# A change to a kernel

A Trainium2 kernel in raw Bass. Each change is traced through the code before it is run; then its result is given, and at the end why.

## The inputs

From the reference program:

~~~python
kernel_name = 'mk_metaformer_d1_conv_nchw1024_d4a4d3'
~~~

The reference program's inputs, by name, type and shape:

~~~text
x: float32 [1, 1024, 64, 64]
L0_conv_log_A: float32 [64]
L0_conv_dt_w: float32 [1, 64]
L0_conv_dt_b: float32 [1]
L0_conv_ln_w: float32 [64, 64]
L0_conv_ln_b: float32 [64, 64]
L0_ffn_in_proj_w: float32 [4096, 1024]
L0_ffn_conv1d_w: float32 [2048, 1, 4]
L0_ffn_conv1d_bias: float32 [2048]
L0_ffn_x_proj_w: float32 [96, 2048]
L0_ffn_dt_proj_w: float32 [2048, 64]
L0_ffn_dt_proj_bias: float32 [2048]
L0_ffn_A_log: float32 [2048, 16]
L0_ffn_D: float32 [2048]
L0_ffn_conv1d_b_w: float32 [2048, 1, 4]
L0_ffn_conv1d_b_bias: float32 [2048]
L0_ffn_x_proj_b_w: float32 [96, 2048]
L0_ffn_dt_proj_b_w: float32 [2048, 64]
L0_ffn_dt_proj_b_bias: float32 [2048]
L0_ffn_A_b_log: float32 [2048, 16]
L0_ffn_D_b: float32 [2048]
L0_ffn_out_proj_w: float32 [1024, 2048]
~~~

## The kernel

This version passes the check below. Parts that the changes do not touch are left out, as marked.

~~~python
from contextlib import ExitStack
import concourse.bass as bass
from concourse import mybir
F32 = mybir.dt.float32
ALU = mybir.AluOpType
ACT = mybir.ActivationFunctionType
P = 128
C = 1024
HW = 4096
ROW = 64
NT = HW // P
KT = C // P
DI = 2048
DB = DI // P
NS = 16
R = 64
XO = R + 2 * NS
T = 512
NCH = HW // T
TB = T // P
TAPS = 4
HALO = TAPS - 1
# ... lines 23 to 34 stand in the diff
LOAD = 16
NPAR = NS + 5
RAISED, UPPER, BIAS_HIGH, BIAS_LOW1, ONE = range(NS, NPAR)
DT_MIN, DT_MAX = 1e-5, 1.0
def ds(start, n):
    return bass.ds(start, n)
def hold(eng, sem, value, passed):
    eng.wait_ge(sem, value)
    eng.sem_inc(passed, 1)
class Scope:
    def __init__(self, nc, stage):
        self.nc, self.stage, self.stack, self.sems = nc, stage, ExitStack(), []
    def __enter__(self):
        self.stack.__enter__()
        return self
    def __exit__(self, *a):
        self.stack.__exit__(*a)
        if self.sems:
            self.nc.clear_and_free_semaphores(self.sems)
            self.nc.all_engine_barrier()
    def sb(self, name, shape):
        return self.stack.enter_context(self.nc.sbuf_tensor(f"{self.stage}_{name}", shape, F32))
    def ps(self, name, shape):
        return self.stack.enter_context(self.nc.psum_tensor(f"{self.stage}_{name}", shape, F32))
    def sem(self, name):
        self.sems.append(self.nc.alloc_semaphore(f"{self.stage}_{name}"))
        return self.sems[-1]
    def block(self):
        return self.stack.enter_context(self.nc.Block())
def stage_channel_norm(nc, passed, xn, ident, mean_w, mean_ps, x_d):
    NX = 3
    FULL, LEFT = NT // NX, NT % NX
    with Scope(nc, "n1") as sc:
        xin = sc.sb("xin", [P, NX, KT, P])
        zero = sc.sb("zero", [P, 512])
        stats = sc.sb("stats", [P, NX, 2, 6])
        mv = sc.sb("mv", [P, NX, 2])
        std = sc.sb("std", [P, NX])
        rstd = sc.sb("rstd", [P, NX])
        xt = sc.ps("xt", [P, NX, C])
        const_ready, x_loaded = sc.sem("const_ready"), [sc.sem(f"x_loaded{i}") for i in range(NX)]
        transposed, var_ready, std_ready = sc.sem("transposed"), sc.sem("var_ready"), sc.sem("std_ready")
        inverted = sc.sem("inverted")
        chain, normalised = sc.sem("chain"), sc.sem("normalised")
        x_v = x_d.rearrange("(k p) t -> p k t", p=P)
        block = sc.block()
        @block.gpsimd
        def _(pool):
            nc.gpsimd.memset(ident[:], 0.0).then_inc(const_ready, 1)
            pool.wait_ge(const_ready, 1)
            nc.gpsimd.affine_select(out=ident[:], in_=ident[:], compare_op=ALU.not_equal, fill=1.0, base=0,
# ... lines 86 to 128 left out
        def _(dve):
            def statistics(j, i):
# ... lines 131 to 134 left out
                hold(dve, chain, j * (2 * NX) + i * 2 + 1, passed)
# ... lines 136 to 138 left out
            def normalise(j, i):
# ... lines 140 to 142 left out
                nc.vector.tensor_scalar(xn[:, ds(j * (NX * C) + i * C, C)], xt[:, i], mv[:, i, 0:1],
                                        rstd[:, i:i + 1], ALU.subtract, ALU.mult).then_inc(normalised, 1)
# ... lines 145 to 210 left out
def stage_channel_scan(nc, passed, xn, ident, rstd2, mv, x_d, lnw_d, lnb_d, dtw_d, dtb_d, loga_d):
    with Scope(nc, "n3") as sc:
# ... lines 213 to 225 left out
        sp_done, decay_done, scan_done = sc.sem("sp_done"), sc.sem("decay_done"), sc.sem("scan_done")
# ... lines 227 to 241 left out
        def _(pool):
            def scale(j):
                for s in range(2):
                    nc.gpsimd.tensor_tensor(xn[:, ds(j * (2 * C) + s * C, C)], xn[:, ds(j * (2 * C) + s * C, C)],
                                            rstd2[:], ALU.mult).then_inc(scaled, 1)
# ... lines 247 to 259 left out
        def _(dve):
# ... lines 261 to 266 left out
            nc.vector.tensor_scalar(row_w[:], row_w[:], dtw[:], None, ALU.mult).then_inc(setup, 1)
# ... lines 268 to 274 left out
            def scan(j):
                for s in range(2):
                    dve.wait_ge(decay_done, j * 2 + s + 3)
                    dve.wait_ge(added, j * 2 + s + 1)
                    nc.vector.tensor_tensor_scan(scanned[:, s], decay[:, s], xn[:, ds(j * (2 * C) + s * C, C)], 0.0,
                                                 ALU.mult, ALU.add).then_inc(scan_done, 1)
                for s in range(2):
                    dve.wait_ge(scan_done, j * 2 + s + 3)
# ... lines 283 to 285 left out
                for s in range(2):
                    hold(dve, added, j * 2 + s + 3, passed)
# ... lines 288 to 290 left out
                for s in range(2):
                    hold(dve, chain, j * 6 + s + 1, passed)
# ... lines 293 to 302 left out
        def _(act):
# ... lines 304 to 309 left out
            def step(j, after=True):
# ... lines 311 to 321 left out
                for s in range(2):
                    act.wait_ge(sp_done, j * 2 + s + 1)
                    act.wait_ge(scan_done, j * 2 + s + 1)
# ... lines 325 to 334 left out
            act.sem_inc(scan_done, 2)
# ... lines 336 to 363 left out
def stage_token_norm(nc, xn, ident, mv, hnT_d, x1T_d, x_pad_d):
    with Scope(nc, "n4") as sc:
# ... lines 366 to 368 left out
        zero = sc.sb("zero", [P, DB * NS])
# ... lines 370 to 388 left out
        def _(dve):
# ... lines 390 to 394 left out
            nc.vector.scalar_tensor_tensor(nmr[:], mv3[:, :, 0], -1.0, rstd[:], ALU.mult,
                                           ALU.mult).then_inc(stats_ready, 1)
# ... lines 397 to 402 left out
        def _(act):
# ... lines 404 to 406 left out
            with act.Fori(0, NT // 2) as j:
# ... lines 408 to 413 left out
                for s in range(2):
                    act.wait_ge(hn_t, j * 2 + s + 3)
                    act.wait_ge(hn_stored[s], (j + 1) * LOAD)
                    nc.scalar.activation(hn_out[:, s], hn_ps[:, s], ACT.Copy).then_inc(hn_copied, 1)
# ... lines 418 to 422 left out
                for s in range(2):
                    pe.wait_ge(x_moved, j * 2 + s + 1)
                    pe.wait_ge(x_copied, j * 2 + s + 1)
                    for k in range(KT):
                        last = nc.tensor.matmul(x_ps[:, s, k * P:(k + 1) * P], xs[:, s, k * P:(k + 1) * P], ident[:],
                                                is_transpose=True, start=(k % 4 == 0), stop=(k % 4 == 3))
                    last.then_inc(x_t, 1)
                    pe.wait_ge(normed, j * 2 + s + 1)
                    pe.wait_ge(hn_copied, j * 2 + s + 1)
                    for k in range(KT):
                        last = nc.tensor.matmul(hn_ps[:, s, k * P:(k + 1) * P], hn[:, s, k * P:(k + 1) * P], ident[:],
                                                is_transpose=True, start=(k % 4 == 0), stop=(k % 4 == 3))
                    last.then_inc(hn_t, 1)
        @block.sync
        def _(sp):
            for s in range(2):
                sp.sem_inc(hn_stored[s], LOAD)
                sp.sem_inc(x_stored[s], LOAD)
            sp.wait_ge(zero_ready, 1)
            for side in (0, HALO + HW):
                sp.dma_start(x_pad_d[:, side:side + HALO].rearrange("(b p) t -> p b t", p=P),
                             zero[:, 0:DB * HALO].rearrange("p (b t) -> p b t", t=HALO)).then_inc(zero_stored, LOAD)
            with sp.Fori(0, NT // 2) as j:
                for s in range(2):
                    sp.wait_ge(x_copied, j * 2 + s + 3)
                    sp.dma_start(x1_v[:, :, ds(j * (2 * P) + s * P, P)],
                                 x_out[:, s].rearrange("p (k t) -> p k t", t=P)).then_inc(x_stored[s], LOAD)
                    sp.wait_ge(hn_copied, j * 2 + s + 3)
                    sp.dma_start(hn_v[:, :, ds(j * (2 * P) + s * P, P)],
                                 hn_out[:, s].rearrange("p (k t) -> p k t", t=P)).then_inc(hn_stored[s], LOAD)
            sp.wait_ge(zero_stored, 2 * LOAD)
            for s in range(2):
                sp.wait_ge(x_stored[s], (NT // 2 + 1) * LOAD)
                sp.wait_ge(hn_stored[s], (NT // 2 + 1) * LOAD)
def stage_scan(nc, ident, hnT_d, winx_d, winz_d, wx_d, wdt_d, convp_d, par_d, skip_d,
               x_pad_d, xc_d, z_d, bc_d, yT_d):
    with Scope(nc, "scan") as sc:
        hn = sc.sb("hn", [P, KT, T])
        win = sc.sb("win", [P, 2, KT, P])
        diag = sc.sb("diag", [P, 2, TAPS, P])
        wx = sc.sb("wx", [P, 2, XO])
        x = sc.sb("x", [P, 2, T + HALO])
        xc_out = sc.sb("xc_out", [P, 2, T])
        z_out = sc.sb("z_out", [P, 2, T])
        proj = sc.sb("proj", [XO, T])
        bcast_b, bcast_c = sc.sb("bcast_b", [P, NS, T]), sc.sb("bcast_c", [P, NS, T])
        par, skip = sc.sb("par", [P, 2 * DB, 1 + NS]), sc.sb("skip", [P, 2 * DB])
        convp = sc.sb("convp", [P, 2 * DB, TAPS + 1])
        prm = sc.sb("prm", [P, 2 * DB, NPAR])
        wdt = sc.sb("wdt", [R, 2, P])
# ... lines 473 to 483 stand in the diff
        h = sc.ps("h", [P, 2, T])
        yT = sc.ps("yT", [P, TB, P])
        proj_ps = sc.ps("proj_ps", [P, T])
        dt_ps, in_ps = sc.ps("dt_ps", [P, T]), sc.ps("in_ps", [P, T])
        names = ("setup", "hn_loaded", "diag_done", "in_mm", "in_copied", "conv_mm", "xc_copied", "proj_mm",
                 "proj_copied", "bc_stored", "dt_mm", "dt_read", "v_done", "mag_done", "ln_done",
                 "delta_done", "par_loaded", "skip_loaded", "prm_step", "prm_shifted", "u_done", "du_done", "ud_done", "exp_done", "w_done",
                 "scan_done", "hc_done", "h_saved", "hc_used", "hp_done", "hp_used", "yT_copied", "stored", "passed",
                 "c_diag_done", "h_turn_mm", "h_turn_copied", "h_turned_used")
        S = {n: sc.sem(n) for n in names}
        b_loaded, c_loaded = [sc.sem(f"b_loaded{g}") for g in range(NG)], [sc.sem(f"c_loaded{g}") for g in range(NG)]
        a_in, p_in, win_in = ([sc.sem(f"{n}{s}") for s in range(2)] for n in ("a_in", "p_in", "win_in"))
        HALF = NCH * DB
        NU = 2 * HALF
        NA = 2
        NPL = 2
        SCR = 4 * NW - 3
        def back(i):
            return i % NU < HALF
        def direction(i):
            return 1 if back(i) else 0
        def block_of(i):
            return (0 if back(i) else DB) + i % DB
        def t0(chunk):
            return (NCH - 1 - chunk) * T if chunk < NCH else (chunk - NCH) * T
        def flip(b, ap):
# ... lines 510 to 517 stand in the diff
            return min(b + DB + 2, HALF) if back(b) else b + 1
        def state_of(b, n):
            i = block_of(b) * NS + n
            return state[:, i:i + 1]
        def decay(b, n):
            return prm[:, block_of(b), n:n + 1]
        NORMAL = dict(into=(0, 2), diag=1, copy=7, conv=5, xc=10, proj=11)
        EARLY = dict(into=(0, 2), diag=1, copy=5, conv=5, xc=8, proj=8)
        LATER = dict(into=(8, 10), diag=6, copy=11, conv=11, xc=12, proj=13)
        def inputs_of(b):
            if b == 0:
                return [(DB, EARLY), (DB + 1, LATER)]
            return [(b + DB + 1, NORMAL)] if b + DB + 1 < NU else []
        def in_steps_of(b):
# ... lines 532 to 538 stand in the diff
            return dict(mm=(8, 12), copy=(12, NS - 1), add=(12, NS - 1))
        SKIP, DT_AT = 11, 13
        def stores_of(b):
            return 1 + sum(2 if back(a) else 1 for a, _ in inputs_of(b)) + (0 if back(b) else 1)
        def stored_to(b):
            return (2 * DB + sum(stores_of(i) for i in range(b + 1))) * LOAD
        block = sc.block()
        @block.sync
        def _(sp):
            def load_win(i):
                src = winx_d if back(i) else winz_d
                sp.dma_start(win[:, i % 2], src[i % DB]).then_inc(win_in[i % 2], LOAD)
            def load_hn(chunk):
                sp.dma_start(hn[:], hnT_d.rearrange("(k p) t -> p k t", p=P)[:, :, ds(t0(chunk), T)]
                             ).then_inc(S["hn_loaded"], LOAD)
            def load_a(a):
                s, db, t = a % 2, a % DB, t0(a // DB)
                if back(a):
                    sp.dma_start(x[:, s, T:T + HALO],
                                 x_pad_d[ds(db * P, P), ds(t + HALO + T, HALO)]).then_inc(a_in[s], LOAD)
                else:
                    sp.dma_start(x[:, s], x_pad_d[ds(db * P, P), ds(t, T + HALO)]).then_inc(a_in[s], LOAD)
                sp.dma_start(wx[:, s], wx_d[direction(a)][db]).then_inc(a_in[s], LOAD)
            def load_p(b):
                sp.dma_start(wdt[:, b % 2], wdt_d[direction(b)][b % DB]).then_inc(p_in[b % 2], LOAD)
                sp.dma_start(xc[:, b % 2], xc_d[b % HALF]).then_inc(p_in[b % 2], LOAD)
            def store_bc(chunk):
                hold(sp, S["proj_copied"], chunk + 1, S["passed"])
                sp.dma_start(bc_d[chunk % NCH], proj[R:XO, :]).then_inc(S["bc_stored"], LOAD)
            def broadcast(chunk, c, g):
                b = chunk * DB - 1
                if chunk and c == 0:
                    hold(sp, S["w_done"], b * NS + g * G + G, S["passed"])
                elif chunk:
                    in_v, in_p = (sum(n < (g + 1) * G for n in ns) for ns in (VN, PN))
                    hold(sp, S["hc_done"], b * NV + in_v + 2, S["passed"])
                    hold(sp, S["hp_done"], b * NP + in_p + NP, S["passed"])
                dst, sem = ((bcast_b, b_loaded), (bcast_c, c_loaded))[c]
                k = chunk % NCH
                src = bc_d[k:k + 1, c * NS + g * G:c * NS + (g + 1) * G].rearrange("o n t -> (o n) t")
                sp.dma_start(dst[:, g * G:(g + 1) * G], src.partition_broadcast(P)).then_inc(sem[g], LOAD)
            def store_x(a):
                if back(a):
                    hold(sp, S["in_copied"], a + 3, S["passed"])
                    sp.dma_start(x_pad_d[ds(a % DB * P, P), ds(t0(a // DB) + HALO, T)],
                                 x[:, a % 2, 0:T]).then_inc(S["stored"], LOAD)
            def store_xc(a):
                hold(sp, S["xc_copied"], a + 3, S["passed"])
                sp.dma_start(xc_d[a % HALF], xc_out[:, a % 2]).then_inc(S["stored"], LOAD)
            def before_scan(a):
                store_x(a)
                store_xc(a)
                hold(sp, S["stored"], (a + 1) * 2 * LOAD, S["passed"])
                hold(sp, S["proj_mm"], a + 1, S["passed"])
                load_a(a + 2)
            def between():
# ... lines 595 to 599 left out
                hold(sp, S["bc_stored"], LOAD, S["passed"])
# ... lines 601 to 605 left out
            def unit(b):
                chunk, at = b // DB, b % DB
                more = b + DB < NU
                if at == 0 and b:
                    broadcast(chunk, 1, 2)
                    broadcast(chunk, 1, 3)
                if b + 2 < NU:
                    hold(sp, S["du_done"], b + 1, S["passed"])
                    load_p(b + 2)
                if at == DB - 1 and more:
                    store_bc(chunk + 1)
                hold(sp, S["yT_copied"], b + 1, S["passed"])
                sp.dma_start(yT_d[direction(b - 1)][(b - 1) % HALF + 1 if b else 0],
                             y_out[:, (b + 1) % 2]).then_inc(S["stored"], LOAD)
                if at == DB - 1 and more:
                    hold(sp, S["bc_stored"], (chunk + 2) * LOAD, S["passed"])
                    for g in range(2):
                        broadcast(chunk + 1, 0, g)
                    if not back(b):
                        hold(sp, S["in_mm"], b + 1, S["passed"])
                        load_hn(chunk + 1)
                    broadcast(chunk + 1, 0, 2)
                for a, _ in inputs_of(b):
                    store_x(a)
                    if back(a) and a % DB == DB - 1:
                        hold(sp, S["in_mm"], a + 1, S["passed"])
                        load_hn(a // DB + 1)
                if at == DB - 1 and more:
# ... lines 634 to 637 left out
                if at == DB - 1 and more:
                    broadcast(chunk + 1, 1, 1)
                if not back(b):
                    hold(sp, S["in_copied"], b + 3, S["passed"])
                    sp.dma_start(z_d[ds(at * P, P), ds(t0(chunk), T)], z_out[:, b % 2]).then_inc(S["stored"], LOAD)
                hold(sp, S["stored"], stored_to(b), S["passed"])
                for a, _ in inputs_of(b):
                    hold(sp, S["proj_mm"], a + 1, S["passed"])
                    if a + 2 < NU:
# ... lines 647 to 649 left out
                if HALF <= b + 2 < NU:
# ... lines 651 to 663 left out
            for j in range(DB // 2):
                for a in (j * 2, j * 2 + 1):
                    if a + 2 < DB:
                        hold(sp, S["in_mm"], a + 1, S["passed"])
# ... lines 668 to 671 left out
            for b in range(NU):
                unit(b)
            hold(sp, S["yT_copied"], NU + 1, S["passed"])
            sp.dma_start(yT_d[0][HALF], y_out[:, 1]).then_inc(S["stored"], LOAD)
            hold(sp, S["stored"], stored_to(NU - 1) + LOAD, S["passed"])
        @block.tensor
        def _(pe):
# ... lines 679 to 687 left out
            def convolution(s, rev, bank=dt_ps[:]):
                for i in range(TAPS):
                    at = HALO - i if rev else i
                    last = nc.tensor.matmul(bank, diag[:, s, i], x[:, s, at:at + T], start=(i == 0),
# ... lines 692 to 696 left out
            def turn(b, k):
                pe.wait_ge(S["scan_done"], b * NS + TN[k] + 1 + SCR)
                pe.wait_ge(S["in_copied"], (in_copies(b) if b or k else DB + 1) + 2)
                if b * NTN + k:
                    pe.wait_ge(S["h_turn_copied"], b * NTN + k)
                for tb in range(TB):
                    last = nc.tensor.matmul(in_ps[:, tb * P:(tb + 1) * P], h_slot(b, TN[k])[:, tb * P:(tb + 1) * P],
                                            ident[:], is_transpose=True, start=(tb == 0), stop=(tb == TB - 1))
                last.then_inc(S["h_turn_mm"], 1)
            def add_turned(b, k):
                pe.wait_ge(S["h_turn_copied"], b * NTN + k + 1)
                pe.wait_ge(S["c_diag_done"], b // DB * NTN + k + 1)
                for tb in range(TB):
                    last = nc.tensor.matmul(yT[:, tb], c_diag[:, k, tb], h_turned[:, tb * P:(tb + 1) * P],
                                            start=False, stop=False)
                last.then_inc(S["h_turned_used"], 1)
            def before_scan(j):
                for s in range(2):
                    pe.wait_ge(S["in_copied"], j * 2 + s + 1)
                    pe.wait_ge(win_in[s], (j + 1) * LOAD)
                    pe.wait_ge(S["hn_loaded"], LOAD)
                    in_proj(s, 0, KT, bank=h[:, s])
                for s in range(2):
                    pe.wait_ge(S["xc_copied"], j * 2 + s + 1)
                    pe.wait_ge(S["diag_done"], j * (2 * TAPS) + s * TAPS + TAPS)
                    pe.wait_ge(S["in_copied"], j * 2 + s + 3)
                    convolution(s, True, bank=da[:, s])
                for s in range(2):
                    pe.wait_ge(S["xc_copied"], j * 2 + s + 3)
                    pe.wait_ge(a_in[s], (j + 1) * (NA * LOAD))
                    project(j * 2 + s)
            def in_step(i, half, b):
                if half == 0:
                    pe.wait_ge(win_in[i % 2], (i // 2 + 1) * LOAD)
                    pe.wait_ge(S["hn_loaded"], (i // DB + 1) * LOAD)
                    pe.wait_ge(S["in_copied"], i + 2)
                    if b or i > DB:
                        pe.wait_ge(S["h_turn_copied"], b * NTN if b else 1)
                    in_proj(i % 2, 0, KT // 2)
                else:
                    in_proj(i % 2, KT // 2, KT)
            def conv_step(a, b):
                pe.wait_ge(S["dt_read"], min(b + 2, NU))
                pe.wait_ge(S["xc_copied"], a + 2)
                pe.wait_ge(S["diag_done"], a * TAPS + TAPS)
                if back(a):
                    pe.wait_ge(S["in_copied"], a + 3)
                else:
                    pe.wait_ge(a_in[a % 2], (a // 2 + 1) * (NA * LOAD))
                convolution(a % 2, back(a))
            def project_step(a):
                if a % DB == 0:
                    pe.wait_ge(S["proj_copied"], a // DB)
                pe.wait_ge(S["xc_copied"], a + 3)
                pe.wait_ge(a_in[a % 2], (a // 2 + 1) * (NA * LOAD))
                project(a)
# ... lines 753 to 760 stand in the diff
                                                    is_transpose=True, start=False, stop=False)
                        last.then_inc(S["hp_used"], 1)
                    early = b + 2 < NU and (b + 2) % DB
                    late = b == 0 or (b + 1) % DB == 0
                    if n == 0 and late and b + 1 < NU:
                        pe.wait_ge(S["dt_read"], b + 1)
                        if b:
                            pe.wait_ge(S["xc_copied"], min(b + DB + 1, NU) + 2)
                        dt_matmul(b + 1)
                    if n == DT_AT and early:
                        pe.wait_ge(S["dt_read"], b + 2)
                        pe.wait_ge(S["xc_copied"], min(b + DB + 2, NU) + 2)
                        dt_matmul(b + 2)
                    for i, when in in_steps_of(b):
                        if n in when["into"]:
                            in_step(i, when["into"].index(n), b)
                    for a, when in ins:
                        if n == when["conv"]:
                            conv_step(a, b)
                        if n == when["proj"]:
                            project_step(a)
                    turns = turn_steps(b)
                    for k in range(NTN):
                        if n == turns["add"][k] and n > turns["mm"][k]:
                            add_turned(b, k)
                        if n == turns["mm"][k]:
                            turn(b, k)
                    if n == SKIP:
                        pe.wait_ge(S["ud_done"], b + 3)
                        for tb in range(TB):
                            nc.tensor.matmul(yT[:, tb], ud[:, tb * P:(tb + 1) * P], ident[:],
                                             is_transpose=True, start=False, stop=False)
                    if n in VN:
                        i = VN.index(n)
                        pe.wait_ge(S["hc_done"], b * NV + i + 3)
                        if i == 0:
                            pe.wait_ge(S["yT_copied"], b + 1)
                        for tb in range(TB):
                            last = nc.tensor.matmul(yT[:, tb], hc_slot(b, n)[:, tb * P:(tb + 1) * P],
                                                    ident[:], is_transpose=True, start=(i == 0 and tb == 0),
                                                    stop=(i == NV - 1 and tb == TB - 1))
                        last.then_inc(S["hc_used"], 1)
            pe.sem_inc(S["hc_used"], NOUT)
            pe.sem_inc(S["hp_used"], NP)
            pe.sem_inc(S["conv_mm"], 2)
            pe.wait_ge(S["setup"], 2)
            for j in range(DB // 2):
                before_scan(j)
            dt_matmul(0)
            for b in range(NU):
                unit(b)
        @block.scalar
        def _(act):
# ... lines 814 to 827 left out
            def delta_step(b):
                act.wait_ge(S["ln_done"], b + 1)
                if b:
                    act.wait_ge(S["du_done"], b)
                nc.scalar.activation(delta[:, b % 2], v[:], ACT.Identity, bias=decay(b, BIAS_HIGH)
                                     ).then_inc(S["delta_done"], 1)
            def in_copy(i):
                act.wait_ge(S["in_mm"], i + 1)
                out = x[:, i % 2, 0:T] if back(i) else z_out[:, i % 2]
                nc.scalar.activation(out, in_ps[:], ACT.Copy).then_inc(S["in_copied"], 1)
            def xc_copy(s, db, bank=dt_ps[:]):
                nc.scalar.activation(xc_out[:, s], bank, ACT.Identity,
                                     bias=convp[:, ds(db, 1), TAPS:TAPS + 1].rearrange("p u k -> p (u k)")
                                     ).then_inc(S["xc_copied"], 1)
            def proj_copy(chunk):
                act.wait_ge(S["proj_mm"], (chunk + 1) * DB)
                if chunk:
                    act.wait_ge(S["bc_stored"], chunk * LOAD)
                    act.wait_ge(S["dt_mm"], chunk * DB)
                nc.scalar.activation(proj[:], proj_ps[0:XO, :], ACT.Copy).then_inc(S["proj_copied"], 1)
            def yT_copy(b):
                if b >= 1:
                    act.wait_ge(S["stored"], stored_to(b - 1))
                act.wait_ge(S["hc_used"], (b + 1) * NV + NOUT)
                nc.scalar.activation(y_out[:, b % 2], yT[:], ACT.Copy).then_inc(S["yT_copied"], 1)
            def turn_copy(b, k):
                act.wait_ge(S["h_turn_mm"], b * NTN + k + 1)
                if b * NTN + k:
                    act.wait_ge(S["h_turned_used"], b * NTN + k)
                nc.scalar.activation(h_turned[:], in_ps[:], ACT.Copy).then_inc(S["h_turn_copied"], 1)
            def diagonal(s, db):
                for i in range(TAPS):
                    nc.scalar.activation(diag[:, s, i], ident[:], ACT.Copy,
                                         scale=convp[:, ds(db, 1), i:i + 1].rearrange("p u k -> p (u k)")
                                         ).then_inc(S["diag_done"], 1)
            def save(b, n):
                act.wait_ge(S["scan_done"], b * NS + (n - 1 + SCR))
                unit_, n_ = (b, n - 2) if n >= 2 else (b - 1, NS - 2 + n)
                col = 0 if back(unit_) else T - 1
                nc.scalar.activation(state_of(unit_, n_), h_slot(unit_, n_)[:, col:col + 1],
                                     ACT.Copy).then_inc(S["h_saved"], 1)
            def before_scan(j):
                for s in range(2):
                    act.wait_ge(a_in[s], (j + 1) * (NA * LOAD))
                    act.wait_ge(S["conv_mm"], j * 2 + s + 1)
                    diagonal(s, j * 2 + s)
                    act.wait_ge(S["in_mm"], j * 2 + s + 1)
                    nc.scalar.activation(x[:, s, 0:T], h[:, s], ACT.Copy).then_inc(S["in_copied"], 1)
                for s in range(2):
                    act.wait_ge(S["conv_mm"], j * 2 + s + 3)
                    xc_copy(s, j * 2 + s, da[:, s])
            def unit(b):
                s, nxt, ins = b % 2, b + 1 < NU, inputs_of(b)
                for n in range(NS):
                    save(b, n)
                    if n == 0:
                        act.wait_ge(S["delta_done"], b + 1)
                    nc.scalar.activation(da[:, n % 2], delta[:, s], ACT.Exp,
                                         scale=decay(b, n)).then_inc(S["exp_done"], 1)
                    if n == 0 and b % DB == DB - 1 and nxt:
                        proj_copy(b // DB + 1)
                    for a, when in ins:
# ... lines 890 to 896 stand in the diff
                        dt_read(b + 1)
                    if nxt and n == (5 if late else 2):
                        clip_step(b + 1)
                    if nxt and n == (6 if late else 4):
                        exp_step(b + 1)
                    for i, when in in_steps_of(b):
                        if n == when["copy"]:
                            if back(i):
                                act.wait_ge(a_in[i % 2], (i // 2 + 1) * (NA * LOAD))
                            else:
                                act.wait_ge(S["stored"], stored_to(b - 2))
                            in_copy(i)
                    if nxt and n == (7 if late else 5):
# ... lines 910 to 920 stand in the diff
                            act.wait_ge(a_in[a % 2], (a // 2 + 1) * (NA * LOAD))
                            act.wait_ge(S["conv_mm"], a + 3)
                            xc_copy(a % 2, block_of(a))
                    for k in range(NTN):
                        if n == turn_steps(b)["copy"][k]:
                            turn_copy(b, k)
            act.sem_inc(S["in_copied"], 2)
            act.sem_inc(S["xc_copied"], 2)
            act.sem_inc(S["exp_done"], NS + 1)
            act.sem_inc(S["ud_done"], 2)
            nc.scalar.preload_act_table_set("natural_log_exp_and_others")
            act.wait_ge(S["setup"], 2)
            act.wait_ge(S["par_loaded"], 4 * LOAD)
            nc.scalar.activation(prm[:, :, 0:NS], par[:, :, 1:1 + NS], ACT.Exp).then_inc(S["prm_step"], 1)
            nc.scalar.activation(prm[:, :, BIAS_HIGH], par[:, :, 0], ACT.Relu).then_inc(S["prm_step"], 1)
            act.wait_ge(S["prm_step"], 2)
            nc.scalar.mul(prm[:, :, 0:NS], prm[:, :, 0:NS], -1.0).then_inc(S["prm_step"], 1)
            nc.scalar.activation(prm[:, :, ONE], prm[:, :, BIAS_HIGH], ACT.Exp, scale=-1.0
                                 ).then_inc(S["prm_step"], 1)
            act.wait_ge(S["prm_step"], 4)
            act.wait_ge(S["prm_shifted"], 3)
            with act.Fori(0, DB // 2) as j:
                before_scan(j)
            proj_copy(0)
            act.wait_ge(S["setup"], 3)
            dt_read(0)
            clip_step(0)
            exp_step(0)
            ln_step(0)
            delta_step(0)
            for b in range(NU):
                unit(b)
            yT_copy(NU - 1)
        @block.gpsimd
        def _(pool):
            def make_diagonal(b, k):
                n = TN[k]
                pool.wait_ge(c_loaded[n // G], (b // DB + 1) * LOAD)
                if b:
                    pool.wait_ge(S["h_turned_used"], (b - 1) * NTN + k + 1)
                nc.gpsimd.tensor_tensor(c_diag[:, k], bcast_c[:, n].rearrange("p (b t) -> p b t", t=P),
                                        ident[:].unsqueeze(1).to_broadcast([P, TB, P]), ALU.mult
                                        ).then_inc(S["c_diag_done"], 1)
# ... lines 964 to 1009 stand in the diff
            weigh_b(0, 0, single=True)
            weigh_b(0, 1)
            for b in range(NU):
                unit(b)
        @block.vector
        def _(dve):
            def scan(b, n):
# ... lines 1017 to 1050 stand in the diff
            dve.wait_ge(S["par_loaded"], 4 * LOAD)
            nc.vector.tensor_scalar(prm[:, :, RAISED], par[:, :, 0], -DT_MIN, None, ALU.add).then_inc(S["prm_shifted"], 1)
            nc.vector.tensor_scalar(prm[:, :, BIAS_LOW1], par[:, :, 0], 0.0, DT_MAX, ALU.min,
                                    ALU.add).then_inc(S["prm_shifted"], 1)
            nc.vector.memset(prm[:, :, UPPER], DT_MAX - DT_MIN).then_inc(S["prm_shifted"], 1)
            dve.wait_ge(S["setup"], 2)
            dve.wait_ge(S["proj_copied"], 1)
# ... lines 1058 to 1063 stand in the diff
        yg = sc.sb("yg", [P, 2, DB, T])
        NY = 4
        yf, yb = sc.sb("yf", [P, NY, T]), sc.sb("yb", [P, NY, T])
        z, sz = sc.sb("z", [P, NY, T]), sc.sb("sz", [P, NY, T])
        x1 = sc.sb("x1", [P, 2, T])
        o, test = sc.sb("o", [P, 2, T]), sc.sb("test", [P, 2, T])
        zero, one, minus = sc.sb("zero", [P, T]), sc.sb("one", [P, T]), sc.sb("minus", [P, T])
        yt_ps, o_ps = sc.ps("yt_ps", [P, 2, T]), sc.ps("o_ps", [P, 2, T])
        w_loaded, const_ready = [sc.sem(f"w_loaded{q}") for q in range(KT)], sc.sem("const_ready")
        y_loaded, x_loaded = [sc.sem(f"y_loaded{s}") for s in range(NY)], [sc.sem(f"x_loaded{s}") for s in range(2)]
        o_stored = [sc.sem(f"o_stored{s}") for s in range(2)]
        summed, silu_done, yt_done, gated = sc.sem("summed"), sc.sem("silu_done"), sc.sem("yt_done"), sc.sem("gated")
        o_mm, o_read, o_step, o_done = sc.sem("o_mm"), sc.sem("o_read"), sc.sem("o_step"), sc.sem("o_done")
        STEPS = 6
        block = sc.block()
        def slot(q, s):
            return q % 2 * 2 + s
        def y_loads(c, q):
            return c * (KT // 2 * 3 * LOAD) + (q // 2 + 1) * 3 * LOAD
        def chunks(eng, prepare, project, ahead=0):
            def step(c, g, q):
                q2 = q + ahead
                if q2 < KT:
                    prepare(c + 1, 1 - g, q2)
                elif not (isinstance(c, int) and c + 2 == NCH):
                    prepare(c + 2, g, q2 - KT)
                project(c, g, q)
            for q in range(KT):
                prepare(0, 0, q)
            for q in range(ahead):
                prepare(1, 1, q)
            with eng.Fori(0, NCH // 2 - 1) as i:
                for g in range(2):
                    for q in range(KT):
                        step(i * 2 + g, g, q)
            for q in range(KT):
                step(NCH - 2, 0, q)
            for q in range(KT):
                project(NCH - 1, 1, q)
        @block.sync
        def _(sp):
            sp.sem_inc(o_stored[0], LOAD)
            sp.sem_inc(o_stored[1], LOAD)
            def prepare(c, g, q):
                for s in range(2):
                    db, i = 2 * q + s, slot(q, s)
                    hold(sp, gated, c * DB + db + 1, passed)
                    sp.dma_start(yf[:, i], yf_d[ds(c * DB + db + 1, 1)].rearrange("o p t d -> (o p) (t d)")
                                 ).then_inc(y_loaded[i], LOAD)
                    sp.dma_start(yb[:, i], yb_d[ds((NCH - 1) * DB + db + 1 - c * DB, 1)]
# ... lines 1114 to 1118 left out
            def project(c, g, q):
                s = q % 2
                hold(sp, o_done, c * KT + q + 1, passed)
                sp.dma_start(x1[:, s], x1T_d[q * P:(q + 1) * P, ds(c * T, T)]).then_inc(x_loaded[s], LOAD)
                hold(sp, o_done, c * KT + q + 3, passed)
# ... lines 1124 to 1168 left out
        def _(dve):
# ... lines 1170 to 1173 left out
            def prepare(c, g, q):
                for s in range(2):
# ... lines 1176 to 1178 left out
                    nc.vector.tensor_tensor(yg[:, g, u], yt_ps[:, s], sz[:, slot(q, s)], ALU.mult).then_inc(gated, 1)
            def project(c, g, q):
                s = q % 2
                def after(step):
                    hold(dve, o_step, c * (KT * STEPS) + (q * STEPS + step), passed)
# ... lines 1184 to 1200 left out
def metaformer(nc, x, dt_w, dt_b, log_a, ln_w, ln_b, winx, winz, wout, wx, wdt, convp, par, skip, out):
# ... lines 1202 to 1205 left out
    xc = scratch("xc", (NCH * DB, P, T))
    bc = scratch("bc", (NCH, 2 * NS, T))
    yT = [scratch(f"yT{d}", (NCH * DB + 1, P, TB, P)) for d in range(2)]
    with Scope(nc, "all") as top:
        ident = top.sb("ident", [P, P])
        passed = top.sem("passed")
        with Scope(nc, "norm") as sc:
# ... lines 1213 to 1216 left out
            with Scope(nc, "mean") as ms:
                mean_ps = ms.ps("mean_ps", [P, C])
                stage_channel_norm(nc, passed, xn, ident, mean_w, mean_ps, x)
                stage_pixel_variance(nc, xn, mean_w, mean_ps, rstd2)
            stage_channel_scan(nc, passed, xn, ident, rstd2, mv, x, ln_w, ln_b, dt_w, dt_b, log_a)
            stage_token_norm(nc, xn, ident, mv, hnT, x1T, x_pad)
        stage_scan(nc, ident, hnT, winx, winz, wx, wdt, convp, par, skip, x_pad, xc, z, bc, yT)
        stage_out(nc, passed, ident, yT[0], yT[1], z, wout, x1T, out)
# ... lines 1225 to 1255 left out
    both = {n: [ap[f"{n}0"], ap[f"{n}1"]] for n in ("wx", "wdt", "convp", "par", "skip")}
# ... lines 1257 to 1260 left out
~~~

## The check

Each version is built for the chip and then run in the instruction-level simulator with its race detector on. The run must end, and the outputs must be finite and agree with the reference within bounds. A version can fail by a data race, a semaphore race, a deadlock, NaN or inf, wrong values, a read of memory that it has not written, or a refusal by the build. The simulator fills memory that was never written with NaN and refuses most reads of bytes that still belong to an earlier tile.

## Change 1, to the kernel above

~~~diff
--- before.py
+++ after.py
@@ -23,12 +23,12 @@
 G = 4
 NG = NS // G
 NOUT = 6
-PN = [2, 5, 8, 11]
-TN = [4, 10]
+PN = [0, 1, 10, 13]
+TN = [4, 7]
 SN = sorted(PN + TN)
 VN = [n for n in range(NS) if n not in SN]
 NV, NP, NTN, NSN = len(VN), len(PN), len(TN), len(SN)
-NHS = 4
+HS = {0: 0, 1: 1, 4: 2, 7: 3, 10: 4, 13: 5}
 NW = 4
 EPS_C, EPS_HW, EPS_T = 1e-6, 1e-5, 1e-5
 FMAX = 3.4028234663852886e38
@@ -473,11 +473,11 @@
         xc = sc.sb("xc", [P, 2, T])
         state = sc.sb("state", [P, 2 * DB * NS])
         v = sc.sb("v", [P, T])
-        delta, u, du = (sc.sb(n, [P, 2, T]) for n in ("delta", "u", "du"))
+        delta, u, du = sc.sb("delta", [P, 2, T]), sc.sb("u", [P, T]), sc.sb("du", [P, T])
         ud = sc.sb("ud", [P, T])
         w = sc.sb("w", [P, NW, G, T])
         hc = sc.sb("hc", [P, NOUT, T])
-        hs, hp = sc.sb("hs", [P, NHS, T]), sc.sb("hp", [P, NP, T])
+        hs, hp = sc.sb("hs", [P, NSN, T]), sc.sb("hp", [P, NP, T])
         c_diag, h_turned = sc.sb("c_diag", [P, NTN, TB, P]), sc.sb("h_turned", [P, T])
         y_out = sc.sb("y_out", [P, 2, TB, P])
         da = sc.ps("da", [P, 2, T])
@@ -510,8 +510,8 @@
             return ap[:, ::-1] if back(b) else ap
         def h_slot(b, n):
             if n in SN:
-                return hs[:, (b * NSN + SN.index(n)) % NHS]
-            return h[:, (b * NV + VN.index(n)) % 2]
+                return hs[:, HS[n]]
+            return h[:, VN.index(n) % 2]
         def hc_slot(b, n):
             return hc[:, (b * NV + VN.index(n)) % NOUT]
         def in_copies(b):
@@ -532,7 +532,7 @@
             if not back(b):
                 return [(b, NORMAL)]
             return [(a, when) for a, when in inputs_of(b) if back(a)]
-        POOL_AT = [5, 8, 11, 14]
+        POOL_AT = [5, 8, 14, 14]
         def turn_steps(b):
             if b == 0:
                 return dict(mm=(6, 12), copy=(10, NS - 1), add=(12, NS - 1))
@@ -753,8 +753,9 @@
             def unit(b):
                 ins = inputs_of(b)
                 for n in range(NS):
-                    if n in POOL_AT:
-                        i = POOL_AT.index(n)
+                    for i in range(NP):
+                        if n != POOL_AT[i]:
+                            continue
                         pe.wait_ge(S["hp_done"], b * NP + i + 1 + NP)
                         for tb in range(TB):
                             last = nc.tensor.matmul(yT[:, tb], hp[:, i, tb * P:(tb + 1) * P], ident[:],
@@ -890,7 +891,7 @@
                         if n == when["diag"]:
                             act.wait_ge(S["conv_mm"], a + 1)
                             diagonal(a % 2, block_of(a))
-                    if n == 2:
+                    if n == 4:
                         yT_copy(b - 1)
                     late = b == 0 or (b + 1) % DB == 0
                     if nxt and n == (4 if late else 1):
@@ -910,11 +911,11 @@
                         ln_step(b + 1)
                     if nxt and n == (8 if late else 6):
                         delta_step(b + 1)
-                    if n == 10:
+                    if n == 5:
                         act.wait_ge(S["skip_loaded"], 2 * DB * LOAD)
                         act.wait_ge(S["u_done"], b + 1)
                         act.wait_ge(S["yT_copied"], b + 1)
-                        nc.scalar.activation(ud[:], u[:, s], ACT.Copy,
+                        nc.scalar.activation(ud[:], u[:], ACT.Copy,
                                              scale=skip[:, block_of(b):block_of(b) + 1]).then_inc(S["ud_done"], 1)
                     for a, when in ins:
                         if n == when["xc"]:
@@ -964,46 +965,44 @@
             def scan_input(b):
                 s = b % 2
                 pool.wait_ge(p_in[s], (b // 2 + 1) * (NPL * LOAD))
-                hold(pool, S["ud_done"], b + 1, S["passed"])
-                nc.gpsimd.tensor_scalar(u[:, s], xc[:, s], 10.0, -10.0, ALU.min, ALU.max).then_inc(S["u_done"], 1)
+                hold(pool, S["ud_done"], b + 2, S["passed"])
+                nc.gpsimd.tensor_scalar(u[:], xc[:, s], 10.0, -10.0, ALU.min, ALU.max).then_inc(S["u_done"], 1)
                 pool.wait_ge(S["u_done"], b + 1)
                 pool.wait_ge(S["delta_done"], b + 1)
-                nc.gpsimd.tensor_tensor(du[:, s], delta[:, s], u[:, s], ALU.mult).then_inc(S["du_done"], 1)
+                nc.gpsimd.tensor_tensor(du[:], delta[:, s], u[:], ALU.mult).then_inc(S["du_done"], 1)
             def weigh_b(b, g, single=False):
-                s = b % 2
                 pool.wait_ge(S["du_done"], b + 1)
                 pool.wait_ge(b_loaded[g], (b // DB + 1) * LOAD)
                 pool.wait_ge(S["scan_done"], b * NS + (g * G + G - NW * G + SCR))
                 if single:
                     for i in range(G):
-                        nc.gpsimd.tensor_tensor(w[:, g, i], du[:, s], bcast_b[:, g * G + i],
+                        nc.gpsimd.tensor_tensor(w[:, g, i], du[:], bcast_b[:, g * G + i],
                                                 ALU.mult).then_inc(S["w_done"], 1)
                 else:
-                    nc.gpsimd.tensor_tensor(w[:, g], du[:, s].unsqueeze(1).to_broadcast([P, G, T]),
+                    nc.gpsimd.tensor_tensor(w[:, g], du[:].unsqueeze(1).to_broadcast([P, G, T]),
                                             bcast_b[:, g * G:(g + 1) * G], ALU.mult).then_inc(S["w_done"], G)
             def weigh_c(b, i):
-                n = PN[i]
-                pool.wait_ge(c_loaded[n // G], (b // DB + 1) * LOAD)
-                pool.wait_ge(S["scan_done"], b * NS + (n + 1 + SCR))
-                pool.wait_ge(S["hp_used"], b * NP + i + 1)
-                nc.gpsimd.tensor_tensor(hp[:, i], h_slot(b, n), bcast_c[:, n], ALU.mult).then_inc(S["hp_done"], 1)
+                first, second = PN[i], PN[i + 1]
+                for n in (first, second):
+                    pool.wait_ge(c_loaded[n // G], (b // DB + 1) * LOAD)
+                pool.wait_ge(S["scan_done"], b * NS + (second + 1 + SCR))
+                pool.wait_ge(S["hp_used"], b * NP + i + 2)
+                nc.gpsimd.tensor_tensor(hp[:, i:i + 2], hs[:, HS[first]:HS[first] + 2],
+                                        bcast_c[:, first:second + 1:second - first], ALU.mult
+                                        ).then_inc(S["hp_done"], 2)
             def unit(b):
                 nxt = b + 1 < NU
                 weigh_b(b, 2)
                 weigh_c(b, 0)
                 weigh_b(b, 3)
-                weigh_c(b, 1)
-                if nxt:
-                    scan_input(b + 1)
-                weigh_c(b, 2)
                 if b % DB == 0:
                     for k in range(NTN):
                         make_diagonal(b, k)
                 if nxt:
+                    scan_input(b + 1)
                     weigh_b(b + 1, 0)
-                weigh_c(b, 3)
-                if nxt:
                     weigh_b(b + 1, 1)
+                weigh_c(b, 2)
             pool.sem_inc(S["hp_done"], NP)
             nc.gpsimd.memset(state[:], 0.0).then_inc(S["setup"], 1)
             scan_input(0)
@@ -1017,34 +1016,28 @@
                 dve.wait_ge(S["exp_done"], b * NS + n + 1 + NS + 1)
                 if n < G or n % G == 0:
                     dve.wait_ge(S["w_done"], b * NS + (n + 1 if n < G else n + G))
-                if n in SN:
-                    g = b * NSN + SN.index(n) - NHS
-                    if g >= 0 and SN[g % NSN] in PN:
-                        dve.wait_ge(S["hp_done"], g // NSN * NP + PN.index(SN[g % NSN]) + 1 + NP)
-                    elif g >= 0:
-                        dve.wait_ge(S["h_turn_mm"], g // NSN * NTN + TN.index(SN[g % NSN]) + 1)
-                else:
+                if n in PN:
+                    dve.wait_ge(S["hp_done"], b * NP + PN.index(n) + 1)
+                elif n in TN and b:
+                    dve.wait_ge(S["h_turn_mm"], (b - 1) * NTN + TN.index(n) + 1)
+                elif n in VN:
                     dve.wait_ge(S["hc_done"], b * NV + VN.index(n) + 1)
                 nc.vector.tensor_tensor_scan(flip(b, h_slot(b, n)), flip(b, da[:, n % 2]), flip(b, w[:, n // G, n % G]),
                                              state_of(b, n), ALU.mult, ALU.add).then_inc(S["scan_done"], 1)
-            def weigh(b, n):
-                i = VN.index(n)
-                dve.wait_ge(c_loaded[n // G], (b // DB + 1) * LOAD)
-                dve.wait_ge(S["scan_done"], b * NS + n + 1 + SCR)
-                dve.wait_ge(S["hc_used"], b * NV + i + 1)
-                if b + 1 < NU or n < NS - 2:
-                    dve.wait_ge(S["h_saved"], b * NS + n + 3)
-                nc.vector.tensor_tensor(hc_slot(b, n), h_slot(b, n), bcast_c[:, n], ALU.mult).then_inc(S["hc_done"], 1)
+            def weigh(b, i):
+                n, at = VN[i], (b * NV + i) % NOUT
+                for m in (n, n + 1):
+                    dve.wait_ge(c_loaded[m // G], (b // DB + 1) * LOAD)
+                dve.wait_ge(S["scan_done"], b * NS + n + 2 + SCR)
+                dve.wait_ge(S["hc_used"], b * NV + i + 2)
+                nc.vector.tensor_tensor(hc[:, at:at + 2], h[:], bcast_c[:, n:n + 2], ALU.mult).then_inc(S["hc_done"], 2)
             def unit(b):
                 for n in range(NS):
                     scan(b, n)
-                    if n in PN:
-                        ready = (n - 2, n - 1)
-                    else:
-                        ready = (n - 1, n) if n in (NS - 3, NS - 1) else ()
-                    for m in ready:
-                        if m in VN:
-                            weigh(b, m)
+                    if n == 0 and b:
+                        weigh(b - 1, NV - 2)
+                    if n in (4, 7, 10, 13):
+                        weigh(b, (n - 4) // 3 * 2)
             dve.sem_inc(S["scan_done"], SCR)
             dve.sem_inc(S["hc_done"], 2)
             nc.vector.memset(yT[:], 0.0).then_inc(S["setup"], 1)
@@ -1058,6 +1051,7 @@
             nc.vector.memset(h[:], 0.0).then_inc(S["setup"], 1)
             for b in range(NU):
                 unit(b)
+            weigh(NU - 1, NV - 2)
 def stage_out(nc, passed, ident, yf_d, yb_d, z_d, wout_d, x1T_d, out_d):
     with Scope(nc, "out") as sc:
         wout = sc.sb("wout", [P, KT, DB, P])
~~~

### Trace

1. The diff in order.
- PN becomes [0,1,10,13] and TN [4,7]. VN is then [2,3,5,6,8,9,11,12,14,15], with NV=10, NP=4, NTN=2, NSN=6. The map HS replaces NHS.
- `u` and `du` shrink to one buffer each; `hs` grows from 4 to 6 slots.
- `h_slot` uses HS and `VN.index(n) % 2`.
- POOL_AT becomes [5,8,14,14], and PE loops over i.
- ACT moves `yT_copy(b - 1)` from n=2 to n=4, and the `ud` activation from n=10 to n=5.
- Pool: `scan_input` waits for `ud_done` b+2, `weigh_c` works on pairs, and the unit is reordered.
- DVE: the scan waits change, `weigh` works on pairs over `h[:]`, its `h_saved` wait is gone, and unit 15's pair moves behind the next unit's scan 0.

2. Space: `u` and `du` give back 2 KiB each, and `hs` takes 2 more slots of 2 KiB. The net is 0. PSUM is unchanged.

3. Do the DVE pairs name the right slots? VN pairs are (2,3),(5,6),(8,9),(11,12),(14,15). Each pair starts at an even index of VN, so each pair is h slots 0,1. `weigh(b, (n - 4) // 3 * 2)` gives i=0,2,4,6 at n=4,7,10,13, and i=8 comes after scan(b+1,0) or after the loop. `at=(10b+i)%6` is 0, 2 or 4, so `at:at+2` fits in 6. `bcast_c[:, n:n + 2]` is consecutive. One input is PSUM and the other SBUF, which is legal.

4. Can hc be overwritten early? The wait is `hc_used >= 10b+i+2`, with 6 given in advance, so the real count is 10b+i-4. The users of the pair six places back are then finished. PE waits `hc_done >= 10b+i+3` against 2 given in advance plus steps of 2. For i=0 the value reaches 10b+4. That holds.

5. Can scan overwrite h before weigh has read it? Scan(b,5) has index 2 and waits for 10b+3. Before weigh(b,0) the value is 10b+2, after it 10b+4. Scan(b,2) waits for 10b+1, while before weigh(b-1,8) the value is 10b. The wait closes this.

6. Can scan overwrite hs early? Scan(b,0) waits `hp_done >= 4b+1`, a real count of 4(b-1)+1, which only weigh_c(b-1,0) gives. Scan(b,10) needs 4(b-1)+3, given by weigh_c(b-1,2). TN 4 and 7 wait for `h_turn_mm` 2(b-1)+1 and +2. HS pairs 0:2 and 4:6 match `bcast_c` entries 0,1 and 10,13 (stop 14, step 3). For `hp`, `hp_used >= 4b+i+2` with 4 given in advance covers both slots.

7. Single `u` and `du`. scan_input(b) waits `ud_done >= b+2` with 2 given in advance, so ACT has finished reading u of b-1. `du` is rewritten after weigh_b(b-1,3), on the same Pool cores and partitions. Each core handles its own 16 partitions in order, and `u_done` of the instruction in between is waited for first. This write needs no cross-core order.

8. Does a cycle arise? ACT at unit b, n=4 waits for all of PE unit b-1. PE at n=14 there needs weigh_c(b-1,2), which stands behind scan_input(b). That needs ud of b-1 (ACT n=5) and delta_step(b) (ACT n=6 or 8), both in ACT unit b-1. weigh(b-1,8) stands behind scan(b,0), whose exp(b,0) precedes n=4. PE at unit b, n=2 waits for `yT_copied` b+1 from ACT n=4. ACT needs scans 0 to 2 before that, and none needs PE past n=2. dt_matmul(b+1) in the late case sits at PE n=0. No cycle there.

9. SP broadcasts: c=1, g=2 waits for in_v=7, satisfied by the pair at 8, and in_p=3, satisfied at 4. Both come from unit b-1 or from behind scan(b,0). weigh_b(b,0) needs only c=0 loads, issued earlier. `make_diagonal` now needs only c group 1. Lines 634 to 637 are left out, so the group-0 C broadcast is not visible.

10. yT accumulation: the first write is at n=2 with start. Pool adds are at 5, 8 and 14, the skip at 11, and the last VN at 15. Nothing writes yT at n<2. `ud` at n=5 follows `yT_copied` b+1, so PE finished the old ud. Both hold.

11. The removed `h_saved` wait. Who else reads h? ACT `save(b, n)` reads a column of state n-2 after `scan_done >= 16b+n-1+13`. Does the next scan overwrite an unsaved column? Scan(b,5) overwrites state 2 only after exp(b,5), which stands behind save(b,4) in ACT's FIFO. Scan(b+1,2) overwrites state 14 after exp(b+1,2), behind save(b+1,0). The data and the carried state survive.

12. Banks are a separate question. `h` is [P,2,T], one 2 KiB bank per slot. weigh(b,0) reads both banks and waits for `scan_done >= 16b+4+13`. save(b,5) reads state 3 in slot 1, with the same threshold 16b+4+13. Scan(b,4) has waited for exp(b,4), so save(b,4) is past, but save(b,5) comes after exp(b,4). weigh waits on `c_loaded`, `scan_done` and `hc_used`, and none of them contains save(b,5). In the reverse direction, save(b,5) does not wait for `hc_done`. The two are unordered.

13. Can they meet in time? After exp(b,4), ACT runs `yT_copy(b - 1)` and, while there is a next unit, dt_read when late or exp_step when not, before save(b,5). DVE does scan 4 and then weigh. An overlap is possible. The same holds for save(b,8) with weigh(b,2), and for save(b+1,1) with weigh(b,8). The Trainium skill's PSUM page says ScalarE and VectorE reading one bank and quadrant together is a collision, reads against reads included. The removed line `dve.wait_ge(S["h_saved"], b * NS + n + 3)` named exactly the save of the state being read. Saves of the SBUF `hs` slots had no such wait, which suggests it kept the engines out of one bank.

14. Weighing: slots, counts, operands and progress close. The one open place is the h bank, read by ACT save and DVE weigh with nothing ordering them, from unit 0 on. The uncertainty is whether the detector counts two reads. If it does not, the version passes, with hs and h overwrites closed by `exp_done`, `hp_done`, `hc_done` and `h_turn_mm`. The forecast is a bank conflict between save(0,5) and weigh(0,0), or the like.

Verdict before the run: it fails with a data race (chance of passing: 46 in 100).

### Result

The version failed with a data race.

~~~text
PsumBankConflict: PSUM bank conflict (core 0): DVE READ(scan_h) and the earlier Activation READ(scan_h) both use PSUM bank 3, partitions 0-31, and nothing orders them: the earlier instruction is Activation instruction #415 and engine DVE is only synchronized with Activation instructions through #412.
Prior Instruction I-40538 : ACT Activation wait:S[scan_scan_done]>=17 out=[dt.float32@scan_state_set+3:[[512, 128], [1, 1]]] in=[dt.float32@scan_h_set+512:[[1024, 128], [1, 1]], 0, 1, 0] func=ActivationFunctionType.Copy  update:S[scan_h_saved]++1
Current Instruction I-70473 : DVE TensorTensor out=[dt.float32@scan_hc_set:[[3072, 128], [1, 1024]]] in=[dt.float32@scan_h_set:[[1024, 128], [1, 1024]], dt.float32@scan_bcast_c_set+1024:[[8192, 128], [1, 1024]]] op=AluOpType.mult  update:S[scan_hc_done]+=2
~~~

## Trying a fix

Steps 12 and 13 found this: the message's Activation read of `scan_h_set+512` is `save(0, 5)`, and its DVE read is `weigh(0, 0)`. The pair's later state n+1 is saved at count `b * NS + n + 4`, so every pair needs that wait.

~~~diff
--- before.py
+++ after.py
@@ -1031,4 +1031,6 @@
                 dve.wait_ge(S["scan_done"], b * NS + n + 2 + SCR)
                 dve.wait_ge(S["hc_used"], b * NV + i + 2)
+                if b + 1 < NU or n < NS - 2:
+                    dve.wait_ge(S["h_saved"], b * NS + n + 4)
                 nc.vector.tensor_tensor(hc[:, at:at + 2], h[:], bcast_c[:, n:n + 2], ALU.mult).then_inc(S["hc_done"], 2)
             def unit(b):
~~~

The wait puts both saves before the paired read; later saves of `h` follow scans that already wait for `hc_done`. The last unit's states 14 and 15 are never saved, hence the guard. The risk is a cycle: `weigh(b, 0)` now waits past `yT_copy(b - 1)` on ACT, and `weigh(b, 2)` past `in_copy`, but neither copy needs the waiting product. A second fault behind the first, or one resting on left-out lines, remains possible. Chance of passing: 83 in 100.

The patched version passed the check.

The pass confirms that the added wait removes the conflict; the patched version was not run on a chip. It cures the fault with a real order and keeps the change's pairs. DVE gives up the freedom to start a pair beside the pending save. "every pair needs that wait" is too wide: the last unit's pair 14, 15 has no later save, and the guard rightly skips it.

## Why change 1 failed

Two engines on one PSUM bank and quadrant have to be ordered, reads against reads included. The rule comes from the simulator's message and the Trainium skill's PSUM page, which measured error 1004 and wrong data for overlapping ScalarE and VectorE reads, so a chip could return wrong data here. Before the change, a wait on `h_saved` held each single-state weigh behind that state's save, except for the last unit's states 14 and 15.

The trace in hindsight. The forecast was right. Step 12 decided it, and its equal thresholds and queue order hold. The result settles step 14's doubt whether "the detector counts two reads". Step 13's further pairs, `save(b,8)` with weigh(b,2) and `save(b+1,1)` with weigh(b,8), recount correctly but are not named by the message; the wait in the patched version covers both. Step 1's "unit 15's pair" is false as worded: the pair of states 14 and 15 moves in every unit, and the last unit's runs after the loop. Step 10's list leaves out the turned adds, which `turn_steps` puts at n=12 and n=15 in every unit, so its "Nothing writes yT at n<2" holds.

To carry over. When an edit widens a VectorE read over several PSUM banks or drops a wait before it, list every ScalarE and TensorE access to those banks in the same quadrants and find the waits and queue order that put each before or after the read, since read against read also collides. A wait that is to put the saves first must cover the last save of the widened range.
